# A change to a kernel

A Trainium2 kernel in raw Bass for eight cores. Each change is traced through the code before it is run; then its result is given, and at the end why.

## The inputs

From the reference program:

~~~python
kernel_name = 'mk_seq_preln_d1_jaxref_1024_e91f5b'
~~~

The reference program's inputs, by name, type and shape, before any split over the cores:

~~~text
L0_attn_x: float32 [8, 2048, 1024]
L0_attn_time_decay: float32 [1024]
L0_attn_time_first: float32 [1024]
L0_attn_time_mix_k: float32 [1, 1, 1024]
L0_attn_time_mix_v: float32 [1, 1, 1024]
L0_attn_time_mix_r: float32 [1, 1, 1024]
L0_attn_W_key: float32 [1024, 1024]
L0_attn_W_value: float32 [1024, 1024]
L0_attn_W_receptance: float32 [1024, 1024]
L0_attn_W_output: float32 [1024, 1024]
L0_ffn_router_w: float32 [1024, 16]
L0_ffn_router_bias: float32 [16]
L0_ffn_expert_gate_w: float32 [15, 1024, 512]
L0_ffn_expert_up_w: float32 [15, 1024, 512]
L0_ffn_expert_down_w: float32 [15, 512, 1024]
L0_ffn_conv_w: float32 [512, 1024, 3]
L0_ffn_shared_up_w: float32 [1024, 512]
L0_ffn_shared_down_w: float32 [512, 1024]
~~~

## The kernel

This version passes the check below. Parts that the changes do not touch are left out, as marked.

~~~python
import numpy as np
import concourse.bass as bass
import concourse.mybir as mybir
from concourse.bass_utils import run_bass_kernel_spmd
from contextlib import ExitStack
F32 = mybir.dt.float32
BF16 = mybir.dt.bfloat16
I32 = mybir.dt.int32
U32 = mybir.dt.uint32
AF = mybir.ActivationFunctionType
OP = mybir.AluOpType
AX = mybir.AxisListType
B, T, C = 8, 2048, 1024
CC = 8
NT = T // 128
NCH = 4
NU = NCH * CC
# ... lines 18 to 21 left out
CAP = 320
# ... lines 23 to 28 left out
S_LAST = NCH - 1
NW = 4
BUF = [0, 1, 0, 1, 0, 1, 0, 1, 0, 1, 2, 0, 3, 1, 2]
# ... lines 32 to 35 left out
class Done:
    def __init__(self, sem, ms, px):
        self.sem, self.ms, self.px, self.v = sem, ms, px, 0
    def __call__(self, inst, key=None):
        inst.then_inc(self.sem, 1)
# ... lines 41 to 43 left out
def stages():
# ... lines 45 to 52 left out
    for e in range(NE):
        for ic in range(ICC):
            out += [("g", (("E", e), ic)), ("u", (("E", e), ic))]
            if e == 0:
                out.append(("sd", 4 + ic))
            if ic == 1 and e in (4, 5):
                out += [("sd", 2 * e), ("sd", 2 * e + 1)]
            if ic == 1 and e in (8, 9):
                out += [("sd", 2 * e - 4), ("sd", 2 * e - 3)]
# ... lines 62 to 65 left out
        out.append(("dn", e))
    return out
def build_one(ms, rec):
    nc = bass.Bass("TRN2", target_bir_lowering=False)
    def MS(key):
        return 1 if rec else ms[key]
    def dram(name, shape, dt=F32, kind="ExternalInput"):
        return nc.dram_tensor(name, shape, dt, kind=kind)
    x_d = dram("x", [T, C])
    wqkv_d = dram("wqkv", [CC, 128, 3 * C])
    wo_d = dram("wo", [128, CC * C])
# ... lines 77 to 83 left out
    su_d = dram("su", [128, ICC * C])
    sd_d = dram("sd", [128, ICC * C])
    rw_d = dram("rw", [128, CC * 16])
    wb_d = dram("wb_d", [len(CASTED), 128, 3 * 4096], BF16, "Internal")
    ln2_d = dram("ln2_d", [T + CAP, C], BF16, "Internal")
    l2T_d = dram("l2T_d", [NCH, 128, CC * 528], BF16, "Internal")
    tab_d = dram("tab_d", [NTAB + 2 * T, 2], F32, "Internal")
    xg_d = dram("xg_d", [NS + 2 * T, C], BF16, "Internal")
    yr_d = dram("yr_d", [NS + T, C], F32, "Internal")
    out_d = dram("out", [T + CAP, C], F32, "ExternalOutput")
    BASE = 16512
    pos = [BASE]
    def place(name, shape, dt, off=None):
        n = int(np.prod(shape[1:])) * (2 if dt == BF16 else 4)
        if off is None:
            off = pos[0]
            pos[0] += -(-n // 32) * 32
        return nc.alloc_sbuf_tensor_at(name, shape, dt, offset=off), off
    wqkv, o_a = place("wqkv", [128, CC, 3, CC, 128], BF16)
    mix0, o_m0 = place("mix0", [128, 3, CC, 512], BF16)
    mix1, o_m1 = place("mix1", [128, 3, CC, 512], BF16)
    mix = [mix0, mix1]
    wo, o_b = place("wo_sb", [128, CC, C], BF16)
    lnT, o_lt = place("lnT", [128, CC, 528], BF16)
    ln2T, o_l2 = place("ln2T", [128, CC, 528], BF16)
    yT0, o_y0 = place("yT0", [128, CC, 512], BF16)
    yT1, o_y1 = place("yT1", [128, CC, 512], BF16)
    yT = [yT0, yT1]
    xr0, o_x = place("xr0", [128, C], F32)
    xr1, _ = place("xr1", [128, C], F32)
    xr = [xr0, xr1]
# ... lines 115 to 127 stand in the diff
    rwS, _ = place("rw_sb", [128, CC, 16], BF16)
    ewt, _ = place("ewt", [128, CC], F32)
    eut, _ = place("eut", [128, CC], F32)
    epst, _ = place("epst", [128, 1], F32)
    car, _ = place("car", [128, CC, 2], F32)
    st1 = [place(f"st1_{i}", [128, 8], F32)[0] for i in range(2)]
    st2 = [place(f"st2_{i}", [128, 8], F32)[0] for i in range(2)]
    bns = [place(f"bns{i}", [128, 2, 6], F32)[0] for i in range(2)]
    lg, _ = place("lg", [128, 4, 16], F32)
    m8, _ = place("m8", [128, 4, 8], F32)
    i8, _ = place("i8", [128, 4, 8], U32)
    oh, _ = place("oh", [128, 4, 2, 16], F32)
    ohr, _ = place("ohr", [128, 4, 2, 16], F32)
    ohb, _ = place("ohb", [128, 4, 16], BF16)
    dl, _ = place("dl", [128, 4, 20], F32)
    cnt, _ = place("cnt", [128, 16], F32)
    ssum, _ = place("ssum", [128, 4], F32)
    okt, _ = place("okt", [128, NT, 2], F32)
    kpt, _ = place("kpt", [128, NT, 2], F32)
    slt, _ = place("slt", [128, NT, 2], F32)
    ef, _ = place("ef", [128, NT, 2], F32)
    rk, _ = place("rk", [128, NT, 2], F32)
    tks, _ = place("tks", [128, NT, 2, 2], F32)
    rowi, _ = place("rowi", [128, NT, 2], I32)
    w15, _ = place("w15", [128, NT], F32)
    flg, _ = place("flg", [128, 1], F32)
    flg_i, _ = place("flg_i", [128, 1], I32)
    assert pos[0] <= 212863, pos[0]
    w_off = [o_m0, o_m1, o_a, o_a + 24576]
    wt = [place(f"wt{j}", [128, 3 * 4096], BF16, w_off[j])[0] for j in range(NW)]
    cwS = [place(f"cwS{ic}", [128, 24, 128], BF16, o_a + 6144 * ic)[0] for ic in range(ICC)]
    suS, _ = place("suS", [128, ICC, CC, 128], BF16, o_a + 24576)
    sdS, _ = place("sdS", [128, ICC, C], BF16, o_a + 24576 + 8192)
    xg = [place(f"xg{j}", [128, NTT, C], BF16, o_b + 6144 * j)[0] for j in range(2)]
    l2r = [place(f"l2r{j}", [128, C], BF16, o_b + 12288 + 2048 * j)[0] for j in range(2)]
    lnS = [place("lnS0", [128, CC, 528], BF16, o_lt)[0], place("lnS1", [128, CC, 528], BF16, o_x)[0]]
    hS = [place(f"hS{j}", [128, ICC, 512], BF16, o_y0 + 4096 * j)[0] for j in range(2)]
    hE = [place(f"hE{j}", [128, ICC, CAP], BF16, o_y1 + 2560 * j)[0] for j in range(2)]
    tabS, _ = place("tabS", [128, NCOL, 2], F32, o_y1 + 5120)
    idxS, _ = place("idxS", [128, NCOL], I32, o_y1 + 5632)
# ... lines 168 to 174 stand in the diff
    fbx = [place(f"fbx{j}", [128, C], F32, o_a + 4096 * j)[0] for j in range(3)]
    fidx, _ = place("fidx", [128, 2, NT], I32, o_a + 12288)
    fidx1, _ = place("fidx1", [128, NT], I32, o_a + 12416)
    fwm, _ = place("fwm", [128, NT, 2], F32, o_a + 12480)
    fz, _ = place("fz", [128, C], F32, o_a + 16384)
# ... lines 180 to 186 left out
    EYE = tri[:, 256:384]
    wraw = tks[:, :, :, 1]
    cur = lnT[:, :, 16:528]
    prev = lnT[:, :, 15:527]
    def lns(q):
# ... lines 192 to 197 stand in the diff
        return wt[BUF[e]][:, 8192:12288].rearrange("p (k o) -> p k o", k=ICC)
    plan = stages()
    gn = {}
    for what, a in plan:
        if what == "g":
            gn[a] = len(gn)
    with ExitStack() as st:
        sem = lambda n: st.enter_context(nc.semaphore(n))
        ps = st.enter_context(nc.psum_tensor("ps", [128, 8, 512], F32))
        pt = [ps[:, 6 + j, :].bitcast(BF16).rearrange("p (k t) -> p k t", k=CC) for j in range(2)]
        s_pe, s_dv, s_sc, s_pl = sem("s_pe"), sem("s_dv"), sem("s_sc"), sem("s_pl")
        s_par, s_cst, s_tri, s_rw, s_tk = sem("s_par"), sem("s_cst"), sem("s_tri"), sem("s_rw"), sem("s_tk")
        s_w = [sem(f"s_w{d}") for d in range(CC)]
# ... lines 211 to 220 stand in the diff
        s_ew = [[sem(f"s_ew{j}_{p}") for p in range(3)] for j in range(NW)]
        s_eb = [[sem(f"s_eb{j}_{p}") for p in range(3)] for j in range(NW)]
        s_ls = [sem(f"s_ls{i}") for i in range(2)]
        s_l2r = [sem(f"s_l2r{i}") for i in range(2)]
        s_t0, s_tb, s_tab, s_z = sem("s_t0"), sem("s_tb"), sem("s_tab"), sem("s_z")
        s_xg = [sem(f"s_xg{i}") for i in range(2)]
        s_acc = [sem(f"s_acc{i}") for i in range(NY)]
        s_fg, s_fs = sem("s_fg"), sem("s_fs")
        PE, DV, SC, PL = Done(s_pe, ms, "t"), Done(s_dv, ms, "v"), Done(s_sc, ms, "s"), Done(s_pl, ms, "p")
        def ytile(e, j):
            return e * NTT + j
        def w_here(eng, e, p):
            nth = len([f for f in range(e + 1) if BUF[f] == BUF[e] and (f in CASTED) == (e in CASTED)])
            eng.wait_ge((s_eb if e in CASTED else s_ew)[BUF[e]][p], 16 * nth)
# ... lines 235 to 241 stand in the diff
                    if BUF[e] == 3:
                        eng.wait_ge(s_pe, MS("t:sd15"))
            elif p < 2:
                eng.wait_ge(s_pe, MS(f"t:u{gn[(('E', f), 2 * p + 1)]}"))
            else:
                eng.wait_ge(s_pe, MS(f"t:d{ytile(f, NTT - 1)}_1"))
        def w_next(what, a):
            if what == "u" and a == (("S", S_LAST), ICC - 1):
                return [(BUF.index(2), p) for p in range(3)]
            if what == "sd" and a == NT - 1:
                return [(BUF.index(3), p) for p in range(3)]
            if what == "u" and a[0][0] == "E" and a[1] % 2 == 1:
                e, p = a[0][1], a[1] // 2
            elif what == "dn":
                e, p = a, 2
            else:
                return []
            return [(f, p) for f in range(e + 1, NE) if BUF[f] == BUF[e]][0:1]
        def acc_no(what, a):
            return acc_order.index((what, a))
        acc_order = []
        for what, a in plan:
            if what == "sd":
# ... lines 265 to 270 stand in the diff
            elif n >= 4:
                eng.wait_ge(s_pe, MS(f"t:u{gn[(('S', 1), ICC - 1)]}"))
        def acc_all(eng, n):
            for r in range(NY):
                k = (n - r + NY - 1) // NY
                if k > 0:
                    eng.wait_ge(s_acc[r], 16 * k)
        def acc_rows(eng, n):
            acc_all(eng, max([m + 1 for m in range(n) if acc_order[m][0] == "dn"], default=0))
# ... lines 280 to 282 left out
        def _(t):
            def unit(n):
                s, d, p = n // CC, n % CC, n % 2
                for b, key in enumerate(("k", "v", "r")):
# ... lines 287 to 290 left out
                    if b == 0 and n >= 1:
                        t.wait_ge(s_sc, MS(f"s:e{n - 1}"))
                    elif b == 1 and n >= 1:
                        t.wait_ge(s_dv, MS(f"v:ev{n - 1}"))
                    elif b == 2 and n >= 2:
                        t.wait_ge(s_dv, MS(f"v:y{n - 2}"))
                    bank = b if b < 2 else 2 + p
                    for kc in range(CC):
                        mm = t.matmul(ps[:, bank, :], wqkv[:, d, b, kc, :], mix[s % 2][:, b, kc, :],
                                      start=(kc == 0), stop=(kc == CC - 1))
                    PE(mm, f"{key}{n}")
            def turn1(g):
                t.wait_ge(s_sc, MS(f"s:ln1n{g}"))
# ... lines 304 to 310 left out
            def turn2(g):
                c, i = g // 4, g % 4
                t.wait_ge(s_sc, MS(f"s:ln2n{g}"))
                if g >= 1:
                    t.wait_ge(s_sc, MS(f"s:l2t{g - 1}"))
                for kc in range(CC):
                    mm = t.transpose(pt[1][:, kc, :], ln2tok[g % 2][:, 128 * kc:128 * (kc + 1)], EYE)
                PE(mm, f"T2_{g}")
            def wo_half(g, h):
# ... lines 320 to 324 left out
                if g >= 1:
                    t.wait_ge(s_dv, MS(f"v:x1_{g - 1}_{h}"))
                for kc in range(CC):
                    mm = t.matmul(ps[:, 4 + h, :], yT[c % 2][:, kc, 128 * i:128 * (i + 1)],
                                  wo[:, kc, 512 * h:512 * (h + 1)], start=(kc == 0), stop=(kc == CC - 1))
                PE(mm, f"wo{g}_{h}")
            def logits(c):
                if c == 0:
                    t.wait_ge(s_rw, 16)
                t.wait_ge(s_sc, MS(f"s:l2t{4 * c + 3}"))
# ... lines 335 to 349 left out
            def gate(a):
# ... lines 351 to 353 left out
                if n == 0:
                    t.wait_ge(s_sc, MS("s:e31"))
                elif n == 1:
                    t.wait_ge(s_dv, MS("v:y30"))
                else:
                    t.wait_ge(s_sc, MS(f"s:si{n - 2}"))
                if kind == "S":
                    if q == 0:
                        t.wait_ge(s_cw[ic], 16)
                    if ic == 0 and q < S_LAST:
                        t.wait_ge(s_ls[q % 2], 16 * (q // 2 + 1))
# ... lines 365 to 368 left out
                else:
                    if ic == 0:
                        last = ytile(q, NTT - 1)
                        t.wait_ge(s_sc, MS(f"s:xt{last - last % 2}"))
# ... lines 373 to 379 left out
            def up(a):
# ... lines 381 to 386 left out
                elif n == 1:
                    t.wait_ge(s_dv, MS("v:y31"))
# ... lines 389 to 398 left out
            def bank_read(h, what, a):
# ... lines 400 to 402 left out
                elif h == 0:
                    t.wait_ge(s_sc, MS(f"s:y{b}"))
                else:
                    t.wait_ge(s_dv, MS(f"v:yo{b}"))
            def shared_down(g):
# ... lines 408 to 414 left out
                t.wait_ge(s_dv, MS(f"v:h{gn[(('S', c), ICC - 1)]}"))
# ... lines 416 to 420 left out
            def turn_rows(e):
                t.wait_ge(s_xg[e % 2], 16 * NTT * (e // 2 + 1))
                for j, (o, w) in enumerate(TOKTILES):
                    q = ytile(e, j)
                    if q == 0:
                        t.wait_ge(s_dv, MS(f"v:rkf{S_LAST}"))
                    elif q == 1:
                        t.wait_ge(s_sc, MS("s:l2t15"))
                    elif q % 2 == 0:
                        t.wait_ge(s_sc, MS(f"s:xt{q - 2}"))
# ... lines 431 to 435 left out
            def down(e):
                w_here(t, e, 2)
                t.wait_ge(s_dv, MS(f"v:h{gn[(('E', e), ICC - 1)]}"))
# ... lines 439 to 466 left out
            for what, a in plan:
                if what == "g":
                    gate(a)
                elif what == "u":
                    up(a)
                elif what == "T2":
                    turn2(a)
                elif what == "wo":
                    wo_half(a, 0)
                    wo_half(a, 1)
                elif what == "lg":
                    logits(a)
                elif what == "rk":
                    ranks(a)
                elif what == "sd":
                    shared_down(a)
                elif what == "T":
                    turn_rows(a)
                elif what == "dn":
                    down(a)
        @blk.vector
        def _(v):
            def settle():
                v.wait_ge(s_dv, DV.v)
            def stats1(g):
# ... lines 492 to 495 left out
                if g >= 2:
                    v.wait_ge(s_sc, MS(f"s:ln1n{g - 2}"))
# ... lines 498 to 510 left out
            def mixmul(s, b):
                settle()
                for cc in range(CC):
                    DV(v.tensor_scalar(mix[s % 2][:, b, cc, :], mix[s % 2][:, 2, cc, :], TM(b, cc), None, OP.mult))
            def mixadd(s, b):
                settle()
                DV(v.tensor_tensor(mix[s % 2][:, b], mix[s % 2][:, b], prev, OP.add), f"x{'kvr'[b]}{s}")
            def y(n):
                s, d = n // CC, n % CC
# ... lines 520 to 531 stand in the diff
                    for i, h in WO_AT.get(e, []) if s >= 1 else []:
                        x1add(4 * (s - 1) + i, h)
                if n >= 2:
                    v.wait_ge(s_pl, MS(f"p:co{n - 2}"))
                DV(v.tensor_tensor_scan(PQ[p][:, 1, 1:513], decay, EV[p][:, 1, :], car[:, d, 1:2], OP.mult, OP.add), f"Q{n}")
                v.wait_ge(s_dv, MS(f"v:ev{n}"))
                DV(v.tensor_tensor_scan(PQ[p][:, 0, 1:513], decay, EV[p][:, 0, :], car[:, d, 0:1], OP.mult, OP.add), f"P{n}")
                if n >= 1:
                    y(n - 1)
# ... lines 541 to 557 stand in the diff
                    v.wait_ge(s_cst, 16)
                v.wait_ge(s_pe, MS(f"t:lg{c}"))
                DV(v.tensor_tensor(lg[:], ps[:, 6, 0:64].rearrange("p (a b) -> p a b", a=4),
                                   RB.unsqueeze(1).broadcast_to([128, 4, 16]), OP.add), f"lgev{c}")
                settle()
# ... lines 563 to 567 left out
                if c >= 1:
                    v.wait_ge(s_sc, MS(f"s:rex{c - 1}"))
# ... lines 570 to 578 left out
                DV(v.tensor_tensor(ohb[:], oh[:, :, 0, :], oh[:, :, 1, :], OP.add), f"oh{c}")
            def place_rows(c):
# ... lines 581 to 583 left out
                DV(v.tensor_tensor(lg[:], ps[:, 6, 0:64].rearrange("p (a b) -> p a b", a=4),
                                   cnt[:].unsqueeze(1).broadcast_to([128, 4, 16]), OP.add))
                settle()
                DV(v.tensor_tensor(cnt[:], cnt[:], ps[:, 6, 64:80], OP.add), f"rkf{c}")
                for i in range(2):
                    DV(v.tensor_tensor(ohr[:, :, i, :], oh[:, :, i, :], lg[:], OP.mult))
                v.wait_ge(s_sc, MS(f"s:rex{c}"))
                DV(v.tensor_reduce(ssum[:], dl[:, :, 0:16], AX.X, OP.add))
                v.wait_ge(s_dv, DV.v - 1)
                DV(v.tensor_reduce(rk[:, gs, :], ohr[:], AX.X, OP.add))
                v.wait_ge(s_dv, DV.v - 1)
                DV(v.scalar_tensor_tensor(ssum[:].unsqueeze(2), ssum[:].unsqueeze(2), 1e-6, dl[:, :, 16:17], OP.mult, OP.add))
                settle()
                DV(v.tensor_scalar(ssum[:], ssum[:], 1.0, None, OP.add))
# ... lines 598 to 603 left out
                DV(v.scalar_tensor_tensor(okt[:, gs, :], rk[:, gs, :], 255.5, okt[:, gs, :], OP.is_gt, OP.add))
                DV(v.scalar_tensor_tensor(slt[:, gs, :], rk[:, gs, :], float(NCOL // NTT), ef[:, gs, :], OP.mult, OP.add))
                DV(v.scalar_tensor_tensor(kpt[:, gs, :], ef[:, gs, :], NE - 0.5, kpt[:, gs, :], OP.is_lt, OP.mult))
                settle()
                DV(v.tensor_tensor(wraw[:, gs, 1:2], wraw[:, gs, 0:1], dl[:, :, 16:17], OP.mult), f"wr{c}")
                DV(v.tensor_scalar(okt[:, gs, :], okt[:, gs, :], float(1 - 128 * NCOL), None, OP.mult))
                settle()
                DV(v.scalar_tensor_tensor(slt[:, gs, :], slt[:, gs, :], float(NTT), okt[:, gs, :], OP.mult, OP.add))
                settle()
                DV(v.tensor_tensor(slt[:, gs, :], slt[:, gs, :], DUMP[:, gs, :], OP.subtract))
                DV(v.scalar_tensor_tensor(okt[:, gs, :], ef[:, gs, :], NE - 0.5, wraw[:, gs, :], OP.is_gt, OP.mult))
                settle()
                DV(v.tensor_tensor(slt[:, gs, :], slt[:, gs, :], kpt[:, gs, :], OP.mult))
                DV(v.tensor_tensor(w15[:, gs].unsqueeze(2), okt[:, gs, 0:1], okt[:, gs, 1:2], OP.add))
                settle()
                DV(v.tensor_tensor(rowi[:, gs, :], slt[:, gs, :], DUMP[:, gs, :], OP.add), f"rows{c}")
            def hmul(a):
                (kind, q), ic = a
                n = gn[a]
                v.wait_ge(s_sc, MS(f"s:si{n}"))
                v.wait_ge(s_pe, MS(f"t:u{n}"))
                pu = 2 * (n % 2) + 1
                if kind == "S":
                    if ic == 0:
                        v.wait_ge(s_pe, MS(f"t:sd{4 * (q - 2) + 3}" if q >= 2 else "t:wo11_1"))
# ... lines 629 to 633 left out
            def shared_out(g):
                n = acc_no("sd", g)
                v.wait_ge(s_pe, MS(f"t:sd{g}"))
# ... lines 637 to 655 left out
            DV(v.memset(ln2tok[0][:], 0.0), "zero")
            DV(v.memset(lnT[:, :, 15:16], 0.0))
            DV(v.memset(ln2T[:, :, 0:16], 0.0), "halo")
            DV(v.memset(car[:], 0.0))
            for i in range(2):
                DV(v.memset(PQ[i][:, :, 0:1], 0.0))
# ... lines 662 to 671 left out
            v.wait_ge(s_sc, MS("s:eu"))
            for s in range(NCH):
                for d in range(CC):
# ... lines 675 to 679 left out
                    if s < S_LAST:
# ... lines 681 to 696 left out
            for what, a in plan:
                if what == "u":
                    hmul(a)
                elif what == "wo":
                    x1add(a, 0)
                    x1add(a, 1)
                elif what == "lg":
                    top2(a)
                elif what == "rk":
                    place_rows(a)
                    if a == S_LAST:
# ... lines 708 to 710 left out
                        DV(v.tensor_copy(flg_i[:], flg[:]), "flag")
                elif what == "sd":
                    shared_out(a)
                elif what == "idx":
                    v.wait_ge(s_tab, 16)
# ... lines 716 to 723 stand in the diff
                elif what == "dn":
                    yout(a)
        @blk.scalar
        def _(s_):
            def ln_stats(src, scr, junk):
                SC(s_.activation(junk, src, AF.Copy, accum_out=scr[:, 0:1]))
                s_.wait_ge(s_sc, SC.v)
                SC(s_.activation(scr[:, 1:2], scr[:, 0:1], AF.Copy, scale=-1.0 / C))
                s_.wait_ge(s_sc, SC.v)
                SC(s_.activation(junk, src, AF.Square, bias=scr[:, 1:2], accum_out=scr[:, 2:3]))
                s_.wait_ge(s_sc, SC.v)
                SC(s_.activation(scr[:, 3:4], scr[:, 2:3], AF.Ln, scale=1.0 / C, bias=epst[:]))
                s_.wait_ge(s_sc, SC.v)
                SC(s_.activation(scr[:, 4:5], scr[:, 3:4], AF.Exp, scale=-0.5))
                s_.wait_ge(s_sc, SC.v)
                SC(s_.activation(scr[:, 5:6], scr[:, 1:2], AF.Copy, scale=scr[:, 4:5]))
            def first1(g):
                scr = st1[g % 2]
                s_.wait_ge(s_dv, MS(f"v:st{g}"))
                SC(s_.activation(scr[:, 3:4], scr[:, 7:8], AF.Ln, bias=epst[:]))
                SC(s_.activation(scr[:, 1:2], scr[:, 6:7], AF.Copy, scale=-1.0))
                s_.wait_ge(s_sc, SC.v - 1)
                SC(s_.activation(scr[:, 4:5], scr[:, 3:4], AF.Exp, scale=-0.5))
                s_.wait_ge(s_sc, SC.v)
                SC(s_.activation(scr[:, 5:6], scr[:, 1:2], AF.Copy, scale=scr[:, 4:5]))
            def stat1(g):
                s_.wait_ge(s_x[g % 2], 16 * ((g - 4) // 2 + 2))
                s_.wait_ge(s_pe, MS(f"t:T1_{g - 1}"))
                ln_stats(xr[g % 2][:], st1[g % 2], ln1tok[:])
            def norm1(g):
                s_.wait_ge(s_sc, SC.v)
                if g >= 1:
                    s_.wait_ge(s_pe, MS(f"t:T1_{g - 1}"))
                SC(s_.activation(ln1tok[:], xsrc(g)[:], AF.Identity, scale=st1[g % 2][:, 4:5], bias=st1[g % 2][:, 5:6]),
                   f"ln1n{g}")
            def stat2(g):
                s_.wait_ge(s_dv, MS(f"v:x1_{g}_1"))
                if g == 0:
                    s_.wait_ge(s_z, 16 * NTT)
# ... lines 763 to 777 stand in the diff
                if g == 0:
                    s_.wait_ge(s_dv, MS("v:halo"))
                s_.wait_ge(s_pe, MS(f"t:T2_{g}"))
                SC(s_.activation(ln2T[:, :, 16 + 128 * i:144 + 128 * i], pt[1], AF.Copy), f"l2t{g}")
# ... lines 782 to 793 stand in the diff
                s_.wait_ge(s_pe, MS(f"t:r{n}"))
                SC(s_.activation(ps[:, 2 + n % 2, :], ps[:, 2 + n % 2, :], AF.Exp, scale=-1.0), f"E{n}")
            def rec_(n):
                s_.wait_ge(s_dv, MS(f"v:D{n}"))
                SC(s_.activation(ps[:, 2 + n % 2, :], ps[:, 2 + n % 2, :], AF.Ln))
                s_.wait_ge(s_sc, SC.v)
                SC(s_.activation(ps[:, 2 + n % 2, :], ps[:, 2 + n % 2, :], AF.Exp, scale=-1.0), f"rec{n}")
            def rex(c):
                s_.wait_ge(s_dv, MS(f"v:dl{c}"))
                SC(s_.activation(dl[:, :, 0:17], dl[:, :, 0:17], AF.Exp), f"rex{c}")
# ... lines 804 to 810 stand in the diff
                w = 512 if a[0][0] == "S" else CAP
                SC(s_.activation(sg[n % 2][:, 0:w], ps[:, 2 * (n % 2), 0:w], AF.Silu), f"si{n}")
            def land_rows(e):
                for j, (o, w) in enumerate(TOKTILES):
                    q = ytile(e, j)
                    if q % 2 == 0:
                        s_.wait_ge(s_pe, MS(f"t:T{q}"))
                        SC(s_.activation(xgT[e % 2][:, :, o:o + w], pt[0][:, :, 0:w], AF.Copy), f"xt{q}")
            def yout(e):
                for j, (o, w) in enumerate(TOKTILES):
                    q = ytile(e, j)
                    n = acc_no("dn", q)
                    s_.wait_ge(s_pe, MS(f"t:d{q}_0"))
                    ring_free(s_, n)
                    SC(s_.activation(ysb[n % NY][0:w, 0:512], ps[0:w, 4, :], AF.Copy, scale=tabS[0:w, q, 1:2]), f"y{q}")
            s_.wait_ge(s_dv, MS("v:eps"))
            for g in range(4):
                first1(g)
                norm1(g)
            s_.wait_ge(s_par, 16)
            SC(s_.activation(ewt[:], par[:, 8:16], AF.Exp))
# ... lines 832 to 844 stand in the diff
                        land2(b + d - 6)
                    if s >= 2 and d == 0:
# ... lines 847 to 868 stand in the diff
                        stat1(a + 4)
                        norm1(a + 4)
            land2(10)
            for what, a in plan:
                if what == "g":
# ... lines 874 to 881 stand in the diff
                    st_ln2(a)
                elif what == "lg":
# ... lines 884 to 891 stand in the diff
                elif what == "dn":
                    yout(a)
        @blk.gpsimd
        def _(g_):
            pieces = [(k, p) for k in range(len(CASTED)) for p in range(3)]
            def to_bf16(m):
                k, p = pieces[m]
                g_.dma_start(wb_d[k][:, 4096 * p:4096 * (p + 1)], ew_d[CASTED[k]][:, 4096 * p:4096 * (p + 1)]
                             ).then_inc(s_wb[k], 16)
            def carry(n):
                d, p = n % CC, n % 2
                g_.wait_ge(s_dv, MS(f"v:dn{n}"))
                PL(g_.tensor_copy(car[:, d, :].unsqueeze(2), PQ[p][:, :, 512:513]), f"co{n}")
                if CC <= n + 2 < NU:
                    g_.wait_ge(s_pl, MS(f"p:co{n + 2 - CC}"))
                    PL(g_.tensor_copy(PQ[p][:, :, 0:1], car[:, (n + 2) % CC, :].unsqueeze(2)), f"ci{n + 2}")
            def table(c):
                g_.wait_ge(s_dv, MS(f"v:rows{c}"))
                if c == 0:
                    g_.wait_ge(s_t0, 16)
                for g in range(4 * c, 4 * c + 4):
                    for k in range(2):
                        g_.indirect_dma_start(tab_d[:], bass.IndirectOffsetOnAxis(ap=rowi[:, g, k:k + 1], axis=0),
                                              tks[:, g, k, :], None).then_inc(s_tb, 16)
            def expert_w(e, p):
                if e in CASTED:
                    return
                w_free(g_, e, p)
                g_.dma_start(wt[BUF[e]][:, 4096 * p:4096 * (p + 1)], ew_d[e][:, 4096 * p:4096 * (p + 1)]
                             ).then_inc(s_ew[BUF[e]][p], 16)
            def rows_in(e):
                if e == 0:
                    g_.wait_ge(s_dv, MS("v:idx"))
                    g_.wait_ge(s_pe, MS("t:wo15_1"))
                    for i in range(2):
                        g_.wait_ge(s_l2s[i], 16 * 8)
                if e >= 2:
                    g_.wait_ge(s_pe, MS(f"t:T{ytile(e - 2, NTT - 1)}"))
                for j, (o, w) in enumerate(TOKTILES):
                    q = ytile(e, j)
                    g_.indirect_dma_start(xg[e % 2][0:w, j, :], None, ln2_d[:],
                                          bass.IndirectOffsetOnAxis(ap=idxS[0:w, q:q + 1], axis=0)
                                          ).then_inc(s_xg[e % 2], 16)
# ... lines 935 to 942 stand in the diff
            def rows_add(e):
                acc_all(g_, acc_no("dn", ytile(e, 0)))
                for j, (o, w) in enumerate(TOKTILES):
                    q = ytile(e, j)
                    n = acc_no("dn", q)
                    g_.wait_ge(s_sc, MS(f"s:y{q}"))
                    g_.wait_ge(s_dv, MS(f"v:yo{q}"))
                    g_.indirect_dma_start(out_d[:], bass.IndirectOffsetOnAxis(ap=idxS[0:w, q:q + 1], axis=0),
                                          ysb[n % NY][0:w, :], None, compute_op=OP.add).then_inc(s_acc[n % NY], 16)
            g_.dma_start(tri[:], tri_d[:]).then_inc(s_tri, 16)
            for i in range(2):
                g_.wait_ge(s_x[i], 16)
                g_.wait_ge(s_x0[i], 16)
            for d in range(3):
                g_.dma_start(wqkv[:, d].rearrange("p b k o -> p (b k o)"), wqkv_d[d]).then_inc(s_w[d], 16)
            g_.dma_start(rwS[:].rearrange("p k o -> p (k o)"), rw_d[:]).then_inc(s_rw, 16)
            m = 0
            for n in range(NU):
                s, d = n // CC, n % CC
                if n + 3 < CC:
                    g_.wait_ge(s_pe, MS(f"t:k{n}"))
                    g_.dma_start(wqkv[:, n + 3].rearrange("p b k o -> p (b k o)"), wqkv_d[n + 3]).then_inc(s_w[n + 3], 16)
                if n == 5:
                    g_.dma_start(wo[:].rearrange("p k o -> p (k o)"), wo_d[:]).then_inc(s_wo, 16)
                if n in CAST_UNITS:
# ... lines 968 to 975 stand in the diff
                if n == 30:
                    g_.wait_ge(s_pe, MS("t:r29"))
                    g_.dma_start(suS[:].rearrange("p i k o -> p (i k o)"), su_d[:]).then_inc(s_su, 16)
                if n < NU - CC:
                    carry(n)
                elif n < NU - 2:
# ... lines 982 to 984 left out
            g_.wait_ge(s_pe, MS("t:r30"))
            g_.dma_start(sdS[:].rearrange("p k o -> p (k o)"), sd_d[:]).then_inc(s_sd, 16)
            for p in range(3):
                expert_w(1, p)
            for what, a in plan:
                if what == "rk":
                    table(a)
                elif what == "sd":
                    shared_add(a)
# ... lines 994 to 999 stand in the diff
                elif what == "dn":
                    rows_add(a)
                elif what == "u" and a[0][0] == "S" and m < len(pieces):
# ... lines 1003 to 1010 stand in the diff
            def ld_x(g):
                if g in (2, 3):
                    sy.dma_start(x1r[g - 2][:], x_d[128 * g:128 * (g + 1), :]).then_inc(s_x0[g - 2], 16)
                    return
                if g >= 4:
# ... lines 1016 to 1032 stand in the diff
                    sy.wait_ge(s_sc, MS("s:ln1n15"))
                    sy.wait_ge(s_pe, MS("t:T1_15"))
                else:
                    sy.wait_ge(s_pe, MS(f"t:u{gn[(('S', q - 2), ICC - 1)]}"))
                sy.dma_start(lnS[q % 2][:].rearrange("p k t -> p (k t)"), l2T_d[q]).then_inc(s_ls[q % 2], 16)
            def ld_l2r(g):
                if g >= 2:
                    sy.wait_ge(s_dv, MS(f"v:so{g - 2}"))
                else:
                    sy.wait_ge(s_pe, MS("t:wo15_1"))
                sy.dma_start(l2r[g % 2][:], ln2_d[128 * g:128 * (g + 1), :]).then_inc(s_l2r[g % 2], 16)
            def expert_w(e, p):
                if e not in CASTED:
                    return
                sy.wait_ge(s_wb[CASTED.index(e)], 16 * 3)
                w_free(sy, e, p)
                sy.dma_start(wt[BUF[e]][:, 4096 * p:4096 * (p + 1)],
                             wb_d[CASTED.index(e)][:, 4096 * p:4096 * (p + 1)]).then_inc(s_eb[BUF[e]][p], 16)
            for g in range(4):
                ld_x(g)
            sy.dma_start(par[:], par_d[:]).then_inc(s_par, 16)
            sy.dma_start(cst[:], cst_d[:]).then_inc(s_cst, 16)
            sy.dma_start(tks[:].rearrange("p a b c -> p (a b c)"), tk_d[:]).then_inc(s_tk, 16)
            sy.dma_start(tab_d[0:NTAB, :].rearrange("(p a) c -> p (a c)", p=128),
                         tab0_d.rearrange("(p a) c -> p (a c)", p=128)).then_inc(s_t0, 16)
            ld_x(4)
            ld_x(5)
            sy.wait_ge(s_dv, MS("v:zero"))
            for o, w in TOKTILES:
                sy.dma_start(ln2_d[T + o:T + o + w, :], ln2tok[0][0:w, :]).then_inc(s_z, 16)
            for s in range(NCH):
# ... lines 1064 to 1099 stand in the diff
                if what == "sd" and a + 2 < NT:
                    ld_l2r(a + 2)
                elif what == "idx":
                    sy.wait_ge(s_tb, 16 * 2 * NT)
                    sy.wait_ge(s_pe, MS("t:wo15_1"))
                    sy.dma_start(tabS[:].rearrange("p a c -> p (a c)"),
                                 tab_d[0:NTAB, :].rearrange("(p a) c -> p (a c)", p=128)).then_inc(s_tab, 16)
                for e, p in w_next(what, a):
                    expert_w(e, p)
        main.close()
        def landed(eng, s_dma, n):
            eng.wait_ge(s_dma, 16 * n)
            if s_dma is s_fg:
                eng.dma_reset(range(s_dma.num, s_dma.num + 1))
            eng.sem_clear(s_dma)
            nc.all_engine_barrier()
        def slots(v, gs, settle):
# ... lines 1117 to 1120 left out
            v.scalar_tensor_tensor(okt[:, gs, :], rk[:, gs, :], -0.5, okt[:, gs, :], OP.is_gt, OP.mult)
            v.tensor_scalar(kpt[:, gs, :], ef[:, gs, :], NE - 0.5, None, OP.is_gt)
            v.scalar_tensor_tensor(slt[:, gs, :], ef[:, gs, :], float(CAP), rk[:, gs, :], OP.mult, OP.add)
            settle()
            v.tensor_tensor(slt[:, gs, :], slt[:, gs, :], tokb, OP.subtract)
            v.scalar_tensor_tensor(okt[:, gs, :], kpt[:, gs, :], 0.5, okt[:, gs, :], OP.is_lt, OP.mult)
            settle()
            v.tensor_tensor(slt[:, gs, :], slt[:, gs, :], okt[:, gs, :], OP.mult)
            v.tensor_tensor(fwm[:, gs, :], wraw[:, gs, :], okt[:, gs, :], OP.mult)
            settle()
            v.tensor_tensor(fidx[:, :, gs].rearrange("p c t -> p t c"), slt[:, gs, :], tokb, OP.add)
            v.scalar_tensor_tensor(kpt[:, gs, 1:2], okt[:, gs, 1:2], float(-T), slt[:, gs, 1:2], OP.mult, OP.add)
            settle()
            v.scalar_tensor_tensor(fidx1[:, gs].unsqueeze(2), kpt[:, gs, 1:2], float(T), tokb[:, :, 1:2], OP.add, OP.add)
        everyone = slice(0, NT)
        most = nc.values_load(flg_i[0:1, 0:1])
        with nc.If(most > CAP):
# ... lines 1138 to 1147 left out
            with nc.Fori(0, PASSES - 1):
                nc.all_engine_barrier()
                nc.vector.tensor_scalar(rk[:], rk[:], float(-CAP), None, OP.add)
# ... lines 1151 to 1192 left out
                for g in range(NT):
                    rows = slice(128 * g, 128 * (g + 1))
                    nc.gpsimd.dma_start(fbx[0][:], out_d[rows, :]).then_inc(s_fg, 16)
# ... lines 1196 to 1204 left out
                    nc.sync.dma_start(out_d[rows, :], fbx[0][:]).then_inc(s_fs, 16)
# ... lines 1206 to 1256 left out
~~~

## The check

Each version is built for the chip and then run in the instruction-level simulator with its race detector on. The run must end, and the outputs must be finite and agree with the reference within bounds. A version can fail by a data race, a semaphore race, a deadlock, NaN or inf, wrong values, a read of memory that it has not written, or a refusal by the build. The simulator fills memory that was never written with NaN and refuses most reads of bytes that still belong to an earlier tile.

## Change 1, to the kernel above

~~~diff
--- before.py
+++ after.py
@@ -115,13 +115,13 @@
     ln1tok, _ = place("ln1tok", [128, C], BF16)
     x1r0, o_x1 = place("x1r0", [128, C], F32)
     x1r1, _ = place("x1r1", [128, C], F32)
-    x1r = [x1r0, x1r1]
     ln2tok = [place(f"ln2tok{i}", [128, C], BF16)[0] for i in range(2)]
     PQ0, o_t = place("PQ0", [128, 2, 516], F32)
     PQ1, _ = place("PQ1", [128, 2, 516], F32)
     PQ = [PQ0, PQ1]
     EV = [place(f"EV{i}", [128, 2, 512], F32)[0] for i in range(2)]
-    DN, _ = place("DN", [128, 2, 512], F32)
+    x1r2, o_sg = place("x1r2", [128, C], F32)
+    x1r = [x1r0, x1r1, x1r2]
     par, _ = place("par_sb", [128, 40], F32)
     cst, _ = place("cst_sb", [128, 80], F32)
     tri, _ = place("tri_sb", [128, 384], BF16)
@@ -168,7 +168,8 @@
     xgT = [place(f"xgT{j}", [128, CC, CAP], BF16, o_x1 + 5120 * j)[0] for j in range(2)]
     ysb = [place(f"ysb{j}", [128, C], F32, o_t + 4096 * j)[0] for j in range(4)]
     ysb += [place(f"ysb{4 + j}", [128, C], F32, o_x + 4096 * j)[0] for j in range(2)]
-    sg = [place(f"sg{j}", [128, 512], F32, o_t + 16384 + 2048 * j)[0] for j in range(2)]
+    sg = [place(f"sg{j}", [128, 512], F32, o_sg + 2048 * j)[0] for j in range(2)]
+    x1m = [place(f"x1m{j}", [128, C], F32, o_m0 + 8192 + 4096 * j)[0] for j in range(4)]
     fbs, _ = place("fbs", [128, CAP], F32, o_m1)
     fby = [place(f"fby{j}", [128, C], F32, o_m1 + 2048 + 4096 * j)[0] for j in range(3)]
     fbl, _ = place("fbl", [128, C], BF16, o_m1 + 14336)
@@ -192,6 +193,8 @@
         return ln2T if q == S_LAST else lnS[q % 2]
     def xsrc(g):
         return x1r[g - 2] if g in (2, 3) else xr[g % 2]
+    def x1t(g):
+        return x1m[g - 12] if g >= 12 else x1r[(g + 1) % 3]
     def w_gu(e, ic, j):
         return wt[BUF[e]][:, (2 * ic + j) * C:(2 * ic + j + 1) * C].rearrange("p (k o) -> p k o", k=CC)
     def w_dn(e):
@@ -211,10 +214,12 @@
         s_wo = sem("s_wo")
         s_x = [sem(f"s_x{i}") for i in range(2)]
         s_x0 = [sem(f"s_x0{i}") for i in range(2)]
-        s_x1l = [sem(f"s_x1l{i}") for i in range(2)]
-        s_x1s = [sem(f"s_x1s{i}") for i in range(2)]
+        s_x1l = [sem(f"s_x1l{i}") for i in range(3)]
+        s_x1s = [sem(f"s_x1s{i}") for i in range(3)]
+        s_x1ml = [sem(f"s_x1ml{i}") for i in range(4)]
+        s_x1ms = sem("s_x1ms")
         s_l2s = [sem(f"s_l2s{i}") for i in range(2)]
-        s_l2T = sem("s_l2T")
+        s_l2T = [sem(f"s_l2T{i}") for i in range(NCH - 1)]
         s_cw = [sem(f"s_cw{i}") for i in range(ICC)]
         s_su, s_sd = sem("s_su"), sem("s_sd")
         s_wb = [sem(f"s_wb{i}") for i in range(len(CASTED))]
@@ -235,7 +240,10 @@
         def w_free(eng, e, p):
             f = max([f for f in range(e) if BUF[f] == BUF[e]], default=None)
             if f is None:
-                if BUF[e] < 2:
+                if BUF[e] == 0 and p > 0:
+                    eng.wait_ge(s_sc, MS("s:ln2n15"))
+                    eng.wait_ge(s_x1ms, 16 * 4)
+                elif BUF[e] < 2:
                     eng.wait_ge(s_pe, MS("t:r23" if BUF[e] == 0 else "t:r31"))
                 else:
                     eng.wait_ge(s_pe, MS(f"t:u{gn[(('S', S_LAST), ICC - 1)]}"))
@@ -265,6 +273,17 @@
                 acc_order.append(("sd", a))
             if what == "dn":
                 acc_order += [("dn", ytile(a, j)) for j in range(NTT)]
+        def x1_here(eng, g):
+            if g >= 12:
+                eng.wait_ge(s_x1ml[g - 12], 16)
+            else:
+                eng.wait_ge(s_x1l[(g + 1) % 3], 16 * ((g + 1) // 3 + ((g + 1) % 3 > 0)))
+        def x1_stored(eng, g):
+            eng.wait_ge(s_x1s[(g + 1) % 3], 16 * ((g + 1) // 3 + ((g + 1) % 3 > 0)))
+        def x1_all(eng):
+            for g in (9, 10, 11):
+                x1_stored(eng, g)
+            eng.wait_ge(s_x1ms, 16 * 4)
         def ring_free(eng, n):
             if n >= NY:
                 eng.wait_ge(s_acc[n % NY], 16 * (n // NY))
@@ -520,12 +539,14 @@
                 if d == 0 and s >= 2:
                     v.wait_ge(s_pe, MS(f"t:wo{4 * (s - 2) + 3}_1"))
                 v.wait_ge(s_sc, MS(f"s:rec{n}"))
-                DV(v.tensor_tensor(yT[s % 2][:, d, :], DN[:, 0, :], ps[:, 2 + n % 2, :], OP.mult), f"y{n}")
+                DV(v.tensor_tensor(yT[s % 2][:, d, :], EV[n % 2][:, 0, :], ps[:, 2 + n % 2, :], OP.mult), f"y{n}")
             def wkv(n):
                 d, p = n % CC, n % 2
                 decay = ewt[:, d:d + 1].broadcast_to([128, 512])
                 v.wait_ge(s_sc, MS(f"s:e{n}"))
                 v.wait_ge(s_pe, MS(f"t:v{n}"))
+                if n >= 2:
+                    v.wait_ge(s_dv, MS(f"v:y{n - 2}"))
                 DV(v.tensor_tensor(EV[p][:, 0, :], EV[p][:, 1, :], ps[:, 1, :], OP.mult), f"ev{n}")
                 if n > CC:
                     s, e = (n - 1) // CC, (n - 1) % CC
@@ -541,17 +562,15 @@
                 v.wait_ge(s_dv, MS(f"v:P{n}"))
                 if n >= CC:
                     v.wait_ge(s_pl, MS(f"p:ci{n}"))
-                if n >= 1:
-                    v.wait_ge(s_dv, MS(f"v:y{n - 1}"))
-                DV(v.scalar_tensor_tensor(DN[:], EV[p][:], eut[:, d:d + 1], PQ[p][:, :, 0:512], OP.mult, OP.add), f"dn{n}")
+                DV(v.scalar_tensor_tensor(EV[p][:], EV[p][:], eut[:, d:d + 1], PQ[p][:, :, 0:512], OP.mult, OP.add), f"dn{n}")
                 v.wait_ge(s_sc, MS(f"s:E{n}"))
                 v.wait_ge(s_dv, MS(f"v:dn{n}"))
-                DV(v.scalar_tensor_tensor(ps[:, 2 + p, :], ps[:, 2 + p, :], 1.0, DN[:, 1, :], OP.add, OP.mult), f"D{n}")
+                DV(v.scalar_tensor_tensor(ps[:, 2 + p, :], ps[:, 2 + p, :], 1.0, EV[p][:, 1, :], OP.add, OP.mult), f"D{n}")
             def x1add(g, h):
                 half = slice(512 * h, 512 * (h + 1))
                 v.wait_ge(s_pe, MS(f"t:wo{g}_{h}"))
-                v.wait_ge(s_x1l[g % 2], 16 * (g // 2 + 1))
-                DV(v.tensor_tensor(x1r[g % 2][:, half], x1r[g % 2][:, half], ps[:, 4 + h, :], OP.add), f"x1_{g}_{h}")
+                x1_here(v, g)
+                DV(v.tensor_tensor(x1t(g)[:, half], x1t(g)[:, half], ps[:, 4 + h, :], OP.add), f"x1_{g}_{h}")
             def top2(c):
                 gs = slice(4 * c, 4 * c + 4)
                 if c == 0:
@@ -716,8 +735,8 @@
                     DV(v.tensor_copy(idxS[:], tabS[:, :, 0]), "idx")
                 elif what == "T":
                     if a == 0:
+                        x1_all(v)
                         for i in range(2):
-                            v.wait_ge(s_x1s[i], 16 * 8)
                             v.wait_ge(s_l2s[i], 16 * 8)
                         v.wait_ge(s_pe, MS("t:T2_15"))
                     land_rows(a)
@@ -763,15 +782,15 @@
                 if g >= 2:
                     s_.wait_ge(s_pe, MS(f"t:T2_{g - 2}"))
                     s_.wait_ge(s_l2s[g % 2], 16 * (g // 2))
-                ln_stats(x1r[g % 2][:], st2[g % 2], ln2tok[g % 2][:])
+                ln_stats(x1t(g)[:], st2[g % 2], ln2tok[g % 2][:])
             def norm2(g):
                 s_.wait_ge(s_sc, SC.v)
-                SC(s_.activation(ln2tok[g % 2][:], x1r[g % 2][:], AF.Identity, scale=st2[g % 2][:, 4:5],
+                SC(s_.activation(ln2tok[g % 2][:], x1t(g)[:], AF.Identity, scale=st2[g % 2][:, 4:5],
                                  bias=st2[g % 2][:, 5:6]), f"ln2n{g}")
             def land2(g):
                 c, i = g // 4, g % 4
                 if i == 0 and c >= 1:
-                    s_.wait_ge(s_l2T, 16 * c)
+                    s_.wait_ge(s_l2T[c - 1], 16 * 4)
                     s_.wait_ge(s_pe, MS(f"t:lg{c - 1}"))
                     s_.wait_ge(s_sc, SC.v)
                     SC(s_.activation(ln2T[:, :, 14:16], ln2T[:, :, 526:528], AF.Copy))
@@ -782,12 +801,9 @@
             def st_ln2(g):
                 s_.wait_ge(s_sc, MS(f"s:ln2n{g}"))
                 s_.dma_start(ln2_d[128 * g:128 * (g + 1), :], ln2tok[g % 2][:]).then_inc(s_l2s[g % 2], 16)
-            def st_l2T(c):
-                s_.wait_ge(s_sc, MS(f"s:l2t{4 * c + 3}"))
-                s_.dma_start(l2T_d[c], ln2T[:].rearrange("p k t -> p (k t)")).then_inc(s_l2T, 16)
             def ex_k(n):
                 if n >= 2:
-                    s_.wait_ge(s_dv, MS(f"v:dn{n - 2}"))
+                    s_.wait_ge(s_dv, MS(f"v:D{n - 2}"))
                 s_.wait_ge(s_pe, MS(f"t:k{n}"))
                 SC(s_.activation(EV[n % 2][:, 1, :], ps[:, 0, :], AF.Exp), f"e{n}")
             def ex_r(n):
@@ -804,7 +820,7 @@
             def silu(a):
                 n = gn[a]
                 if n == 0:
-                    s_.wait_ge(s_dv, MS("v:y31"))
+                    x1_stored(s_, 10)
                 s_.wait_ge(s_pe, MS(f"t:g{n}"))
                 if n >= 2:
                     s_.wait_ge(s_dv, MS(f"v:h{n - 2}"))
@@ -832,13 +848,13 @@
             s_.wait_ge(s_sc, SC.v)
             SC(s_.activation(ewt[:], ewt[:], AF.Exp, scale=-1.0))
             SC(s_.activation(eut[:], par[:, 0:8], AF.Exp), "eu")
+            ex_k(0)
             stat1(4)
             norm1(4)
             for s in range(NCH):
                 for d in range(CC):
                     n = CC * s + d
                     a, b = 4 * (s + 1), 4 * (s - 1)
-                    ex_k(n)
                     if s >= 2 and d == 6:
                         rex(s - 2)
                     if s >= 1 and d in (6, 7):
@@ -847,22 +863,21 @@
                         land2(b - 2)
                     if s >= 2 and d == 3:
                         land2(b - 1)
+                    ex_r(n)
+                    if n + 1 < NU:
+                        ex_k(n + 1)
                     if s >= 2 and d == 1:
                         norm2(b - 1)
                         st_ln2(b - 1)
                     if s < S_LAST and d <= 2:
                         stat1(a + 1 + d)
-                    ex_r(n)
-                    if s < S_LAST and d <= 2:
                         norm1(a + 1 + d)
                     if s >= 1 and 4 <= d <= 6:
                         stat2(b + d - 4)
+                        norm2(b + d - 4)
                     rec_(n)
                     if s >= 1 and 4 <= d <= 6:
-                        norm2(b + d - 4)
                         st_ln2(b + d - 4)
-                    if s >= 2 and d == 4:
-                        st_l2T(s - 2)
                     if s >= 2 and d == 0:
                         stat2(b - 1)
                     if s + 2 < NCH and d == 7:
@@ -874,8 +889,6 @@
                     silu(a)
                 elif what == "T2":
                     land2(a)
-                    if a == 11:
-                        st_l2T(2)
                 elif what == "ln2":
                     stat2(a)
                     norm2(a)
@@ -884,8 +897,8 @@
                     rex(a)
                 elif what == "T":
                     if a == 0:
+                        x1_all(s_)
                         for i in range(2):
-                            s_.wait_ge(s_x1s[i], 16 * 8)
                             s_.wait_ge(s_l2s[i], 16 * 8)
                         s_.wait_ge(s_pe, MS("t:T2_15"))
                     land_rows(a)
@@ -935,8 +948,7 @@
             def shared_add(g):
                 n = acc_no("sd", g)
                 if g == 0:
-                    for i in range(2):
-                        g_.wait_ge(s_x1s[i], 16 * 8)
+                    x1_all(g_)
                 acc_rows(g_, n)
                 g_.wait_ge(s_dv, MS(f"v:so{g}"))
                 g_.dma_start(out_d[128 * g:128 * (g + 1), :], ysb[n % NY][:], accum_op=OP.add).then_inc(s_acc[n % NY], 16)
@@ -968,8 +980,7 @@
                     to_bf16(m)
                     m += 1
                 if n == 24:
-                    for p in range(3):
-                        expert_w(0, p)
+                    expert_w(0, 0)
                 if 25 <= n <= 28:
                     g_.wait_ge(s_pe, MS(f"t:r{n - 1}"))
                     g_.dma_start(cwS[n - 25][:].rearrange("p k o -> p (k o)"), cw_d[n - 25]).then_inc(s_cw[n - 25], 16)
@@ -994,6 +1005,8 @@
                 elif what == "idx":
                     rows_in(0)
                     rows_in(1)
+                    expert_w(0, 1)
+                    expert_w(0, 2)
                 elif what == "T":
                     if a + 2 < NE:
                         rows_in(a + 2)
@@ -1003,8 +1016,12 @@
                     g_.wait_ge(s_pe, MS(f"t:u{gn[a]}"))
                     to_bf16(m)
                     m += 1
-                for e, p in w_next(what, a):
-                    expert_w(e, p)
+                if what == "dn":
+                    for e, p in w_next("u", (("E", a), 1)) + w_next("u", (("E", a), 3)) + w_next("dn", a):
+                        expert_w(e, p)
+                elif what == "sd" or (what == "u" and a[0][0] == "S"):
+                    for e, p in w_next(what, a):
+                        expert_w(e, p)
             acc_all(g_, len(acc_order))
         @blk.sync
         def _(sy):
@@ -1016,17 +1033,28 @@
                     sy.wait_ge(s_sc, MS(f"s:ln1n{g - 2 if g >= 6 else g - 4}"))
                 sy.dma_start(xr[g % 2][:], x_d[128 * g:128 * (g + 1), :]).then_inc(s_x[g % 2], 16)
             def ld_x1(g):
-                if g < 2:
-                    sy.wait_ge(s_sc, MS(f"s:ln1n{g + 2}"))
-                else:
-                    sy.wait_ge(s_x1s[g % 2], 16 * (g // 2))
-                    sy.wait_ge(s_sc, MS(f"s:ln2n{g - 2}"))
-                sy.dma_start(x1r[g % 2][:], x_d[128 * g:128 * (g + 1), :]).then_inc(s_x1l[g % 2], 16)
+                if g >= 12:
+                    sy.wait_ge(s_pe, MS("t:r23"))
+                    sy.dma_start(x1t(g)[:], x_d[128 * g:128 * (g + 1), :]).then_inc(s_x1ml[g - 12], 16)
+                    return
+                if g >= 3:
+                    x1_stored(sy, g - 3)
+                    sy.wait_ge(s_sc, MS(f"s:ln2n{g - 3}"))
+                elif g != 1:
+                    sy.wait_ge(s_sc, MS("s:ln1n3"))
+                sy.dma_start(x1t(g)[:], x_d[128 * g:128 * (g + 1), :]).then_inc(s_x1l[(g + 1) % 3], 16)
             def st_x1(g):
                 sy.wait_ge(s_dv, MS(f"v:x1_{g}_1"))
-                sy.dma_start(out_d[128 * g:128 * (g + 1), :], x1r[g % 2][:]).then_inc(s_x1s[g % 2], 16)
+                sy.dma_start(out_d[128 * g:128 * (g + 1), :], x1t(g)[:]).then_inc(
+                    s_x1ms if g >= 12 else s_x1s[(g + 1) % 3], 16)
+            def st_l2T(g):
+                c, o = g // 4, 16 + 128 * (g % 4)
+                h = 2 if g % 4 == 0 else 0
+                sy.wait_ge(s_sc, MS(f"s:l2t{g}"))
+                sy.dma_start(l2T_d[c].rearrange("p (k t) -> p k t", k=CC)[:, :, o - h:o + 128],
+                             ln2T[:, :, o - h:o + 128]).then_inc(s_l2T[c], 16)
             def ld_ls(q):
-                sy.wait_ge(s_l2T, 16 * (q + 1))
+                sy.wait_ge(s_l2T[q], 16 * 4)
                 if q == 0:
                     sy.wait_ge(s_dv, MS("v:xr3"))
                 elif q == 1:
@@ -1064,36 +1092,44 @@
                 a, b = 4 * (s + 1), 4 * (s - 1)
                 if s < S_LAST:
                     ld_x(a + 2)
-                if s == 1:
-                    ld_x1(b)
                 if s >= 2:
                     st_x1(b - 1)
+                    st_l2T(b - 2)
                 if s < S_LAST:
                     ld_x(a + 3)
                 if s >= 1:
                     ld_x1(b + 1)
                 if s + 2 < NCH:
                     ld_x(a + 4)
+                if s >= 1:
+                    ld_x1(b + 2)
+                if s + 2 < NCH:
                     ld_x(a + 5)
+                if s == 0:
+                    ld_x1(0)
+                if s >= 2:
+                    st_l2T(b - 1)
                 if s == S_LAST:
+                    for g in range(12, 16):
+                        ld_x1(g)
                     ld_ls(0)
                 if s >= 1:
                     st_x1(b)
-                    ld_x1(b + 2)
+                    ld_x1(b + 3)
                     st_x1(b + 1)
-                    ld_x1(b + 3)
+                    st_l2T(b)
                     st_x1(b + 2)
+                    st_l2T(b + 1)
                     if s < S_LAST:
                         ld_x1(b + 4)
             ld_ls(1)
-            ld_x1(12)
             st_x1(11)
-            ld_x1(13)
-            for g in range(12, 16):
+            st_l2T(10)
+            st_x1(12)
+            st_l2T(11)
+            ld_ls(2)
+            for g in range(13, 16):
                 st_x1(g)
-                if g < 14:
-                    ld_x1(g + 2)
-            ld_ls(2)
             ld_l2r(0)
             ld_l2r(1)
             for what, a in plan:
~~~

### Trace

1. The hunks, in order.
   - `DN` becomes `x1r2` (same 4096 bytes). `sg` moves to `o_sg`, and `x1m[0..3]` alias `o_m0+8192` to `o_m0+24576`.
   - `x1t(g)` picks slot `(g+1)%3`, or `x1m[g-12]`.
   - Semaphores: three each of `s_x1l`/`s_x1s`, four `s_x1ml`, `s_x1ms`, and one `s_l2T` per stored chunk.
   - `w_free` gets a case for buffer 0 with p>0. `x1_here`, `x1_stored` and `x1_all` are added.
   - Vector: `dn` writes in place into `EV`, `y` reads `EV`, and `ev` waits on `y{n-2}`.
   - Scalar: `ex_k(n+1)` follows `ex_r(n)`, the layer-norm work moves after it, and `st_l2T` leaves.
   - GpSimd: expert 0 pieces 1 and 2 load later, and expert loads batch at `dn`.
   - Sync: `st_l2T` goes per 128 columns, and the load/store order changes.

2. Slot counts. `16 * ((g + 1) // 3 + ((g + 1) % 3 > 0))` gives g=0 (slot 1) 16, g=1 (slot 2) 16, g=2 (slot 0) 16, g=3 (slot 1) 32, g=10 (slot 2) 64, g=11 (slot 0) 64. Each is that slot's ordinal use, so `x1_all` (64 on each slot plus 64 on `s_x1ms`) covers all 16 stores. Reload g waits for `x1_stored(g-3)` and `s:ln2n{g-3}`, both the store's and scalar's reads. First uses: slots 1 and 0 held x rows 3 and 2, and `s:ln1n3` closes that. Slot 2 is fresh, so g=1 needs no wait.

3. Could `sg` collide with `x1r2`? Slot 2 holds g=1, 4, 7, 10. The first `silu` waits `x1_stored(s_, 10)`, and scalar's own reads of g=10 ended before T2_10, which `land2(10)` has waited for. Closed.

4. `x1m` in `mix0`. Rows 12..15 load after `t:r23`, the last matmul that reads `mix0`, and stage 3 uses `mix1`. Expert 0 piece 0 covers bytes 0..8191, below `x1m`. Pieces 1 and 2 cover 8192..24575 and wait for `s:ln2n15` and `s_x1ms` at 64. Every reader of `x1m` is behind one of these.

5. `EV` in place. `dn{n}` waits for P{n}, which follows Q{n} on the same queue. D{n} waits `v:dn{n}`. `y{n}` waits rec{n}, which waits D{n}. The rewriters are `ev{n+2}`, waiting `v:y{n}`, and `ex_k(n+2)`, waiting `v:D{n}`. So `[:,0]` and `[:,1]` are both held long enough. y(30) runs inside wkv(31), after ev31, which needs only y29. No cycle. Rewriting `EV` elementwise over itself keeps the same pattern on input and output.

6. Does `ex_k(n+1)` before `rec_(n)` deadlock? k{n+1} needs `s:e{n}`, already emitted, and PE's r{n} needs y{n-2}, hence rec{n-2}, emitted two trips earlier. D{n-1} needs E{n-1}. At d=7, next-stage mixing rests on ln1n{a+3} from d=2. The possible trap is a PE transpose between units n and n+1 whose ln1n or ln2n is now emitted after `ex_k(n+1)`. The PE unit loop (439-466) is left out. The printed landings lag: norm2(b) at d=4 lands at d=6, and norm2(b-1) at d=1 lands at d=3, which allows a transpose after unit n+1. No cycle is printed.

7. `st_l2T` counts. Stage 1 stores g=0,1. Stage 2 stores 2,3,4,5. Stage 3 stores 6,7,8,9. Then come 10 and 11. Each chunk gets four increments of 16, and `land2(4c)` and `ld_ls(q)` wait for the full 64, so no partial fill can be mistaken; the Trainium skill on DMA says only the full count proves landing. `ln2T` is not overwritten before the stores have read it.

8. Sync order. In stage 2, `st_l2T(2)` waits land2(2) at d=2. `ld_x(15)` follows, and scalar needs x15 only at stat1(15) later in d=2. In stage 3, `ld_x1(9)` follows `st_l2T(6)`, landed at d=2, while ln2 of row 9 is at d=5. In the tail, `ld_ls(2)` waits on S0's last up before `st_x1(13..15)`. S0 needs `x1_stored(10)`, already issued, and the waiters on `s_x1ms` (expert 0, shared_add, T) sit after S0. `land2(12)` waits `s_l2T[2]`, whose last store follows `st_x1(12)`; that needs wo12, which does not wait for land2(12).

9. Which columns are stored? g%4==0 stores 14:144, and the rest 144:528. Columns 0:14 of `l2T_d[c]` are never written, yet `ld_ls` loads all 528 into `lnS`. Before, the whole `ln2T`, with its zeroed 0:16, was stored. Do the NaN columns reach arithmetic? `cwS` has 24 = 3 x 8 blocks, and the carry is `ln2T[:, :, 14:16]`, so three taps start at columns 14, 15 and 16; the matmul slices themselves are left out. Two halo columns are written with h=2. So the raw columns are only moved by a DMA. Whether the simulator objects to that move is uncertain. The printed passing code also accumulates padding rows into `out_d[T:]` with no printed earlier write, which hints at tolerance but does not prove it.

10. GpSimd loads. At `dn` a, the three pieces of the next user of the buffer wait for u and d of expert a, both in PE's past by then. `w_next` for sd15 and the last S up still fires, so experts 10 and 12 are loaded. Expert 0's late pieces follow `rows_in(1)` and depend on nothing in expert 0.

11. Weighing. Slots, counts, aliases and the in-place `EV` all close. The riskiest new access is the full-width `ld_ls` over columns 0:14 of `l2T_d`, closed for arithmetic by the halo of two written columns, with the moved bytes themselves left as the chief doubt. Second is the early `ex_k(n+1)` against unseen PE transposes. The forecast leans to a pass.

Verdict before the run: it passes the check (chance of passing: 63 in 100).

### Result

The version produced NaN or inf.

~~~text
NonfiniteError: l2T_d has 14336 nan elements, 2.6515151515151514%
~~~

## Trying a fix

Step 9 found this: `st_l2T` with h=2 leaves columns 0:14 of `l2T_d` unwritten. The message's 14336 is 128*8*14, and 2.65% is its share of one chunk, 128*8*528, as `ld_ls` reads it. The repair can write those columns; storing the zeroed halo of `ln2T` from column 0 restores the old contents for all three chunks.

~~~diff
--- before.py
+++ after.py
@@ -1050,5 +1050,5 @@
             def st_l2T(g):
                 c, o = g // 4, 16 + 128 * (g % 4)
-                h = 2 if g % 4 == 0 else 0
+                h = 16 if g % 4 == 0 else 0
                 sy.wait_ge(s_sc, MS(f"s:l2t{g}"))
                 sy.dma_start(l2T_d[c].rearrange("p (k t) -> p k t", k=CC)[:, :, o - h:o + 128],
~~~

With h=16 the first store of each chunk covers columns 0:144, so the four stores cover all 528. The zeros were set by the memset marked `halo`, which `land2(0)` waits for before `l2t0`, and no printed line rewrites 0:14. Counts stay at four increments of 16, and no space is added. What remains is a later fault that the stopped run hid, in the tail or the expert loads; every printed wait there closes. Chance of passing: 84 in 100.

The patched version passed the check.

The run confirms that storing columns 0:144 in the first store of each chunk removes the NaN read; it shows no later fault either, though the patched version was not run on a chip. The patch cures the fault: every column that `ld_ls` loads is now written, and no wait is added. It gives up only the narrower store, by 14 columns per block and chunk. No other printed place needs the same mend.

## Why change 1 failed

The deciding rule is in the check's statement: memory never written holds NaN, and a plain load of it fails the version. The message names `l2T_d`, which in the printed lines only the DMA of `ld_ls` reads, so a DMA that only moves the bytes counts as a read. Before the change the scalar queue's `st_l2T` stored the whole of `ln2T`, zeroed columns 0:14 included. On a chip the stray bytes would likely be moved and never computed with, if the lowest of the three taps starts at column 14, as the 24 blocks of `cwS` and the two carried columns suggest; the matmul slices that would prove it are left out.

The trace in hindsight. Step 9 found the place and computed the right columns, then asked only whether the NaN reaches arithmetic, and left the move itself as "uncertain". The check as printed lists "a read of memory that it has not written" among the failures, so the load alone is enough and the step should have become the finding.

The hint of tolerance taken from `out_d[T:]` was weak. That is an accumulating scatter into an output with padding rows, not a plain load of an internal tensor.

Step 11 then called the access "closed for arithmetic" and ranked a certain read of unwritten bytes as a mere doubt beside a pass.

Step 8 places the landings of rows 2 and 6 at d=2, but the code calls `land2(b - 2)` under `if s >= 2 and d == 0:`, so they land at d=0; the earlier landing leaves the order it checks intact. Step 9 speaks of a stored `ln2T` "with its zeroed 0:16"; that holds for chunk 0 alone, because from chunk 1 on `land2` has copied the carry into columns 14:16. Only columns 0:14 stay zero throughout, and they are the ones that the change left unwritten in `l2T_d`. Recounted, these numbers hold: the store ordinals of step 2, the `x1m` bytes of step 4 and the four stores per chunk in step 7. The patched version keeps all of those.

To carry over. When a whole-tile store is split into partial stores, compare the union of the columns written with the columns each later load reads. Under a checker that fills unwritten memory with NaN and fails a read of it, a DMA that only moves the missing columns already fails.
